# A change to a kernel

A Trainium2 kernel in raw Bass. Each change is traced through the code before it is run; then its result is given, and at the end why.

## The inputs

From the reference program:

~~~python
kernel_name = 'mk_macaron_d1_jaxref_r4_7e7b45'
_drawn_inputs = setup_inputs
def setup_inputs(seed: int=0):
    np.random.seed(seed)
    _w = jnp.asarray
    def _L0_attn_setup():
        import jax, jax.numpy as jnp
        import numpy as np
        DT = 0.01
        DAMP_MIN = 0.0005
        BATCH, SEQ, D_IN, N_STATE = (16, 512, 256, 128)
        key = jax.random.key(seed)
        k1, k2, k3, k4, k5 = jax.random.split(key, 5)
        u = jax.random.normal(k1, (BATCH, SEQ, D_IN), jnp.float32)
        A_real = jnp.minimum(jax.random.normal(k2, (N_STATE,), jnp.float32) * 0.1 - DAMP_MIN, -DAMP_MIN)
        A_imag = jax.random.normal(k3, (N_STATE,), jnp.float32)
        B = jax.random.normal(k4, (N_STATE, D_IN), jnp.float32) * 0.02
        C = jax.random.normal(k5, (D_IN, N_STATE), jnp.float32) * 0.02
        return {'u': u, 'A_real': A_real, 'A_imag': A_imag, 'B': B, 'C': C}
    _L0_attn_in = _L0_attn_setup()
    def _L0_ffn_setup():
        import jax, jax.numpy as jnp
        import numpy as np
        B, S, D, E, F = (2, 512, 256, 8, 1024)
        key = jax.random.key(seed)
        ks = jax.random.split(key, 4)
        return {'hidden_states': jax.random.normal(ks[0], (B, S, D), dtype=jnp.float32), 'Wr': jax.random.normal(ks[1], (D, E), dtype=jnp.float32) * (1.0 / np.sqrt(D)), 'W1': jax.random.normal(ks[2], (E, D, F), dtype=jnp.float32) * (1.0 / np.sqrt(D)), 'b1': jnp.zeros((E, F), dtype=jnp.float32), 'W2': jax.random.normal(ks[3], (E, F, D), dtype=jnp.float32) * (1.0 / np.sqrt(F)), 'b2': jnp.zeros((E, D), dtype=jnp.float32)}
    _L0_ffn_in = _L0_ffn_setup()
    _d = {'L0_attn_u': _L0_attn_in['u'], 'L0_attn_A_real': _L0_attn_in['A_real'], 'L0_attn_A_imag': _L0_attn_in['A_imag'], 'L0_attn_B': _L0_attn_in['B'], 'L0_attn_C': _L0_attn_in['C'], 'L0_ffn_Wr': _L0_ffn_in['Wr'], 'L0_ffn_W1': _L0_ffn_in['W1'], 'L0_ffn_b1': _L0_ffn_in['b1'], 'L0_ffn_W2': _L0_ffn_in['W2'], 'L0_ffn_b2': _L0_ffn_in['b2']}
    _x0 = _d['L0_attn_u']
    _d['L0_attn_u'] = jax.random.normal(jax.random.fold_in(jax.random.key(seed), 1), (1, 4096, 256), dtype=_x0.dtype)
    del _x0
    return _d
def setup_inputs(seed=0):
    import zlib
    import numpy as np
    out = dict(_drawn_inputs(seed))
    spreads = {'L0_ffn_b1': (0.0, 0.279), 'L0_ffn_b2': (0.0, 0.1)}
    factors = {}
    for name, (base, spread) in spreads.items():
        noise = np.random.default_rng([zlib.crc32(name.encode()), seed]).standard_normal(out[name].shape)
        drawn = base * np.exp(spread * noise) if base else spread * noise
        out[name] = jnp.asarray(drawn.astype(out[name].dtype))
    for name, factor in factors.items():
        out[name] = (out[name] * factor).astype(out[name].dtype)
    return out
~~~

## The kernel

This version passes the check below. Parts that the changes do not touch are left out, as marked.

~~~python
from contextlib import ExitStack
import concourse.bass as bass
from concourse import mybir
F32 = mybir.dt.float32
F16 = mybir.dt.float16
BF16 = mybir.dt.bfloat16
I32 = mybir.dt.int32
U32 = mybir.dt.uint32
U8 = mybir.dt.uint8
ALU = mybir.AluOpType
ACT = mybir.ActivationFunctionType
AX = mybir.AxisListType.X
ABSMAX = bass.bass_isa.ReduceOp.absmax
P = 128
T = 4096
D = 256
DC = D // P
E = 8
F = 1024
FC = F // P
N = 128
NJ = T // P
CH = 512
CT = CH // P
NC = T // CH
NT = NJ + E - 1
XS = 5
GR = 8
RING = 6
EPS = 1e-5
DT = 0.01
BIG = 8192.0
SX = 2.0 ** 10
TOP = 2.0 ** 14
HB = float(D)
EXPONENT = 0x7F800000
TINY = 1e-30
WE = DC * F
WB = 2 * WE * 2
LAG = 4
TURNS = NT // RING
AHEAD = 2
def hold(engine, held, sem, value):
    engine.wait_ge(sem, value)
    if not isinstance(value, int):
        engine.sem_inc(held, 1)
def tile(turn, k):
    turn, k = turn + k // RING, k % RING
    return turn * RING + k, k, turn
def over_tiles(engine, step):
    for k in range(RING):
        step(0, k)
    with engine.Fori(1, TURNS) as it:
        for k in range(RING):
            step(it, k)
    for k in range(NT - TURNS * RING):
        step(TURNS, k)
def chunk(turn, k):
    turn, k = turn + k // 2, k % 2
    return turn * 2 + k, k, turn
def before(q, end):
    return not isinstance(q, int) or q < end
def has(q, n):
    return not isinstance(q, int) or q >= n
class Chain:
    def __init__(self, engine, sem, held=None):
        self.engine, self.sem, self.held = engine, sem, held
        self.n = 0
        self.turns = 0
    def link(self, instruction):
        instruction.then_inc(self.sem, 1)
        self.n += 1
        hold(self.engine, self.held, self.sem, self.turns + self.n)
    def over_chunks(self, step):
        start = self.n
        step(0, 0)
        step(0, 1)
        first = self.n - start
        with self.engine.Fori(1, NC // 2 - 1) as it:
            self.turns, self.n = it * first, start
            step(it, 0)
            step(it, 1)
            assert self.n - start == first
        self.turns, self.n = 0, start + first * (NC // 2 - 1)
        step(NC // 2 - 1, 0)
        step(NC // 2 - 1, 1)
def macaron(nc, A):
    u, out = A["L0_attn_u"][0], A["out"][0]
    x1_dram = nc.dram_tensor("x_after_ffn1", [T, D], F32, kind="Internal").ap()
    rec_dram = {ph: nc.dram_tensor(f"records_{ph}", [T, 4], F32, kind="Internal").ap() for ph in (1, 2)}
    x2_dram = nc.dram_tensor("x_after_ssm", [T, D], F32, kind="Internal").ap()
    ctx = ExitStack()
    with ctx:
        def sb(name, shape, dt=F32):
            return ctx.enter_context(nc.sbuf_tensor(name, shape, dt))
        def sem(name):
            return ctx.enter_context(nc.semaphore(name))
        ARENA = 15872
# ... lines 99 to 104 left out
        earlier = sb("earlier", [P, P], BF16)
# ... lines 106 to 115 left out
        ev = sb("ev", [P, 24])
        turn = sb("turn", [P, 2, CH])
        back = sb("back", [P, 2, CH])
        rho = sb("rho", [P, 1])
        state = sb("state", [P, 2])
# ... lines 121 to 126 left out
        wscale = sb("wscale", [P, 2 * E])
# ... lines 128 to 135 left out
        eid = sb("eid", [P, NT], I32)
        def view(at, *shape, dt=F32):
            size = 1
            for s in shape:
                size *= s
            words = size // 2 if dt in (F16, BF16) else size
            assert at + words <= ARENA
            a = big[:, 2 * E * WB + 4 * at:2 * E * WB + 4 * (at + words)].bitcast(dt)
            names = "abcd"[:len(shape)]
            if len(shape) == 1:
                return a
            return a.rearrange("p (" + " ".join(names) + ") -> p " + " ".join(names),
                               **{n: s for n, s in zip(names, shape)})
# ... lines 149 to 151 left out
        sval = view(8192, NJ, 2, NT, dt=BF16)
        q1 = view(9472, NJ, NT, dt=BF16)
        onerow = view(10240, NJ, P, dt=BF16)
        rt = [view(14336 + 256 * k, E * NJ) for k in range(6)]
        hb = [view(k * 1024, FC, P) for k in range(2)]
        hs = [view(2048 + k * 1024, 2, FC, P, dt=F16) for k in range(2)]
        xg = [view(4096 + k * D, D) for k in range(RING)]
        xng = [view(5632 + k * D, D) for k in range(2)]
        xts = [view(6144 + k * 256, 2, DC, P, dt=F16) for k in range(2)]
        og = [view(6656 + k * D, D) for k in range(2)]
        b2b = view(7168, E * D)
        xs = [view(k * CT * D, CT, D) for k in range(XS)]
        uns = [view(5120 + k * CT * D, CT, D) for k in range(2)]
        uts = view(7168, DC, CH)
        xn3 = [view(8192 + k * CT * D, CT, D) for k in range(2)]
        xt3 = view(10240, DC, CH)
        mod = view(11264, 2, CH)
        aa = view(12288, 2, CH)
        zz = view(13312, 2, CH)
        hr = [view(14336 + k * CH, CH) for k in range(2)]
        spare = sb("spare", [P, 1])
        recf = sb("recf", [P, RING, 4])
        gidx = sb("gidx", [P, RING, 2], I32)
        sidx = sb("sidx", [P, RING], I32)
        stats = sb("stats", [P, 4, CT, 6])
        mv = sb("mv", [P, 4, CT, 2])
        ve = sb("ve", [P, 4, CT])
        nm = sb("nm", [P, 2, CT])
        rs = sb("rs", [P, 2, CT])
        nb = sb("nb", [P, 4, CT])
        bank = [ctx.enter_context(nc.psum_tensor(f"bank{k}", [P, 512], F32)) for k in range(8)]
# ... lines 183 to 189 left out
        dve_chain = sem("dve_chain")
        pool_chain = sem("pool_chain")
        pool_held, act_held, dve_held = sem("pool_held"), sem("act_held"), sem("dve_held")
        rho_in = sem("rho_in")
        rho_out = sem("rho_out")
        a_stats = sem("a_stats")
        a_nb = sem("a_nb")
        s_nb = sem("s_nb")
        s_zi = sem("s_zi")
        s_ai = sem("s_ai")
        s_nb3 = sem("s_nb3")
        a_xn = sem("a_xn")
        a_t = sem("a_t")
        a_xt = sem("a_xt")
        a_lg = sem("a_lg")
        a_lgsb = sem("a_lgsb")
        w_max = sem("w_max")
        w_all = sem("w_all")
        w_sc = sem("w_sc")
        w_hi = sem("w_hi")
        w_ws = sem("w_ws")
        w_lo = sem("w_lo")
        b1_max = sem("b1_max")
        b1_all = sem("b1_all")
        inv_done = sem("inv_done")
        S = {}
        for ph in (1, 2):
            S[ph] = {k: sem(f"{k}_{ph}") for k in (
                "diff exps onehot counts rec_ready rec_stored pos row rowused sorted_sb b2in gidx sidx xn turned "
                "xt_hi xt m1 gelu h_hi hsplit m2 o_chain o").split()}
            S[ph]["gath"] = [sem(f"gath{k}_{ph}") for k in range(RING)]
            S[ph]["scat"] = [sem(f"scat{k}_{ph}") for k in range(RING)]
        sx = [sem(f"s_load{k}") for k in range(XS)]
        s_store = [sem(f"s_store{k}") for k in range(XS)]
        s_stats, s_un, s_ut, s_uts, s_g, s_in, s_hr, s_y, s_x2, s_st3, s_xn3, s_t3, s_xt3, s_lg, s_lgsb = (
            sem(n) for n in ("s_stats s_un s_ut s_uts s_g s_in s_hr s_y s_x2 s_st3 s_xn3 s_t3 s_xt3 s_lg "
                             "s_lgsb").split())
        W1 = A["L0_ffn_W1"].rearrange("e (c p) f -> e p c f", p=P)
        W2 = A["L0_ffn_W2"].rearrange("e (c p) d -> e p c d", p=P)
# ... lines 229 to 231 left out
        ENTRY = NC // 2
        def in_slot(k):
            return len(range(k, NT, RING))
        def later(it):
            return not (isinstance(it, int) and it == 0)
        def at(q, n):
            return bass.ds(q * n, n)
        def weight_parts(e, which):
            a = big[:, bass.ds(e * (2 * WB) + which * WB, WB)].bitcast(F16)
            if which == 0:
                a = a.rearrange("p (h w) -> p h w", h=2)
            else:
                a = a.rearrange("p (f h d) -> p h f d", f=FC, h=2)
            return a[:, 0], a[:, 1]
        def raw(e, which):
            a = big[:, bass.ds(e * (2 * WB) + (which + LAG) * WB, WB)].bitcast(F32)
            return a if which == 0 else a.rearrange("p (f d) -> p f d", f=FC)
        braw = view(14336, D)
        craw = view(14592, DC, N)
        b1raw = view(14848, P)[0:E * FC]
        araw = sb("araw", [P, 2])
        NPAR = 6
        block = ctx.enter_context(nc.Block())
        @block.sync
        def _(sp):
            sp.dma_start(araw[:, 0:1], A["L0_attn_A_real"].unsqueeze(1)).then_inc(par_in, 16)
            sp.dma_start(araw[:, 1:2], A["L0_attn_A_imag"].unsqueeze(1)).then_inc(par_in, 16)
            sp.dma_start(braw, A["L0_attn_B"]).then_inc(par_in, 16)
            sp.dma_start(craw, A["L0_attn_C"].rearrange("(c p) n -> p c n", p=P)).then_inc(par_in, 16)
            sp.dma_start(wr[:], A["L0_ffn_Wr"].rearrange("(c p) e -> p c e", p=P)).then_inc(par_in, 16)
            sp.dma_start(b1raw, A["L0_ffn_b1"].rearrange("e (c p) -> (e c) p", p=P)).then_inc(par_in, 16)
            def load_x(turn, k):
                c, k, turn = chunk(turn, k)
                if has(c, 2):
                    sp.wait_ge(a_xn, c - 1)
                sp.dma_start(xc[k], u_chunks[bass.ds(c, 1)].squeeze(0)).then_inc(xload[k], 16)
            def load_weights(turn, k):
                e, k, turn = chunk(turn, k)
                for which, W in enumerate((W1, W2)):
                    sp.dma_start(big[:, bass.ds(e * (2 * WB) + (which + LAG) * WB, WB)].bitcast(F32)
                                 .rearrange("p (c f) -> p c f", c=W.shape[2]),
                                 W[bass.ds(e, 1)].squeeze(0)).then_inc(wload[2 * k + which], 16)
            def entry(turn, k):
                c = chunk(turn, k)[0]
                if before(c, NC - 1):
                    load_weights(turn, k + 1)
                if before(c, NC - 2):
                    load_x(turn, k + 2)
            load_x(0, 0)
            load_weights(0, 0)
            load_x(0, 1)
            Chain(sp, None).over_chunks(entry)
            def load_b2(ph):
                sp.wait_ge(S[ph]["sorted_sb"], 1)
                if ph == 1:
                    sp.wait_ge(w_lo, 2 * E)
                sp.dma_start(b2b, A["L0_ffn_b2"].rearrange("e d -> (e d)").partition_broadcast(P)) \
                    .then_inc(S[ph]["b2in"], 16)
            def store_records(ph):
                sp.wait_ge(S[ph]["rec_ready"], 1)
                sp.dma_start(rec_dram[ph].rearrange("(p j) k -> p j k", p=P), records[:]).then_inc(S[ph]["rec_stored"], 16)
            store_records(1)
            load_b2(1)
            for k in range(RING):
                sp.wait_ge(S[1]["scat"][k], 16 * in_slot(k))
            for c in range(XS):
                sp.dma_start(xs[c], x1_chunks[c]).then_inc(sx[c], 16)
            for c in range(NC):
                sp.wait_ge(s_x2, c + 1)
                sp.dma_start(x2_chunks[c], xs[c % XS]).then_inc(s_store[c % XS], 16)
                new = c - 1 + XS
                if c >= 1 and new < NC:
                    sp.wait_ge(s_store[new % XS], 16 * (new // XS))
                    sp.wait_ge(s_xn3, c)
                    sp.dma_start(xs[new % XS], x1_chunks[new]).then_inc(sx[new % XS], 16)
            store_records(2)
            load_b2(2)
            for k in range(RING):
                sp.wait_ge(S[2]["scat"][k], 16 * in_slot(k))
        @block.gpsimd
        def _(pool):
            chain = Chain(pool, pool_chain, pool_held)
            pool.iota(iota_i[:], [[1, P]], base=0, channel_multiplier=0).then_inc(iota_done, 1)
            pool.iota(part_i[:], [[0, 1]], base=0, channel_multiplier=1).then_inc(iota_done, 1)
            pool.memset(mhalf[:], -0.5).then_inc(iota_done, 1)
            hold(pool, pool_held, iota_done, 3)
            def inv_std(slot, means, to, ready, n, done):
                hold(pool, pool_held, ready, n)
                chain.link(pool.tensor_tensor(to, ve[:, slot, :], mhalf[:], ALU.pow))
                pool.tensor_tensor(nb[:, slot, :], means, to, ALU.mult).then_inc(done, 1)
            def entry_std(turn, k):
                c, k, turn = chunk(turn, k)
                if has(c, 2):
                    hold(pool, pool_held, a_xn, c - 1)
                inv_std(k, nmean[:, at(c, CT)], rstd[:, at(c, CT)], a_stats, c + 1, a_nb)
            def low_parts(turn, k):
                e, k, turn = chunk(turn, k)
                for which in range(2):
                    hi, lo = weight_parts(e, which)
                    hold(pool, pool_held, w_ws, 2 * e + which + 1)
                    pool.tensor_tensor(lo, raw(e, which), hi, ALU.subtract).then_inc(w_lo, 1)
            def entry(turn, k):
                c = chunk(turn, k)[0]
                if before(c, NC - 1):
                    entry_std(turn, k + 1)
                hold(pool, pool_held, w_max, 2 * c + 2)
                pool.partition_all_reduce(wall2[:, k, :], wmax2[:, k, :], P, ABSMAX).then_inc(w_all, 1)
                if has(c, 1):
                    low_parts(turn, k - 1)
            entry_std(0, 0)
            hold(pool, pool_held, rho_in, 1)
            pool.tensor_tensor(ev[:, 13:14], ev[:, 12:13], mhalf[:, 0:1], ALU.pow).then_inc(rho_out, 1)
            chain.over_chunks(entry)
            hold(pool, pool_held, b1_max, 1)
            pool.partition_all_reduce(b1all[:], b1max[:], P, ABSMAX).then_inc(b1_all, 1)
            low_parts(NC // 2 - 1, 1)
            def ffn(ph, src, dst):
                s = S[ph]
                table = src
                hold(pool, pool_held, s["sorted_sb"], 1)
                hold(pool, pool_held, s["rec_stored"], 16)
                if ph == 2:
                    for k in range(XS):
                        hold(pool, pool_held, s_store[k], 16 * len(range(k, NC, XS)))
                else:
                    hold(pool, pool_held, w_lo, 2 * E)
                def fetch(turn, k):
                    q, k, turn = tile(turn, k)
                    if has(q, RING):
                        hold(pool, pool_held, s["o"], q - RING + 1)
                    pool.tensor_copy(gidx[:, k, :], sorti[:, at(q, 1), 0:2].squeeze(1)).then_inc(s["gidx"], 1)
                    hold(pool, pool_held, s["gidx"], q + 1)
                    for to, source, index in ((xg[k], table, 0), (recf[:, k, :], rec_dram[ph], 1)):
                        pool.indirect_dma_start(to, None, source, bass.IndirectOffsetOnAxis(
                            ap=gidx[:, k, index:index + 1].bitcast(U32), axis=0)).then_inc(s["gath"][k], 16)
                def norm(turn, k):
                    q, k, turn = tile(turn, k)
                    if has(q, 2):
                        hold(pool, pool_held, s["turned"], q - 1)
                    hold(pool, pool_held, s["gath"][k], turn * 32 + 32)
                    pool.tensor_scalar(xng[k % 2], xg[k], recf[:, k, 0:1], recf[:, k, 1:2], ALU.add, ALU.mult) \
                        .then_inc(s["xn"], 1)
                def scatter(turn, k):
                    q, k, turn = tile(turn, k)
                    hold(pool, pool_held, s["o"], q + 1)
                    pool.tensor_copy(sidx[:, k:k + 1], sorti[:, at(q, 1), 2:3].squeeze(1)).then_inc(s["sidx"], 1)
                    hold(pool, pool_held, s["sidx"], q + 1)
                    pool.indirect_dma_start(dst, bass.IndirectOffsetOnAxis(ap=sidx[:, k:k + 1].bitcast(U32), axis=0),
                                            og[k % 2], None, bounds_check=T - 1, oob_is_err=False) \
                        .then_inc(s["scat"][k], 16)
                def step(turn, k):
                    q = tile(turn, k)[0]
                    if has(q, AHEAD):
                        norm(turn, k - AHEAD)
                    if has(q, RING):
                        scatter(turn, k - RING)
                    fetch(turn, k)
                over_tiles(pool, step)
                left = NT - TURNS * RING
                for k in range(left - AHEAD, left):
                    norm(TURNS, k)
                for k in range(left - RING, left):
                    scatter(TURNS, k)
            ffn(1, u, x1_dram)
            for c in range(-2, NC + 1):
                if 0 <= c < NC:
                    hold(pool, pool_held, s_zi, c + 1)
                    pool.tensor_tensor(aa[:, 1, :], zz[:, 1, :], back[:, 1, :], ALU.mult).then_inc(s_ai, 1)
                if c + 2 < NC:
                    n = c + 2
                    if n >= 2:
                        hold(pool, pool_held, s_un, n - 1)
                    inv_std(n % 2, nm[:, n % 2, :], rs[:, n % 2, :], s_stats, n + 1, s_nb)
                if c >= 1:
                    d = c - 1
                    if d >= 2:
                        hold(pool, pool_held, s_xn3, d - 1)
                    inv_std(2 + d % 2, nmean[:, d * CT:(d + 1) * CT], rstd[:, d * CT:(d + 1) * CT], s_st3, d + 1, s_nb3)
            ffn(2, x2_dram, out)
        @block.scalar
        def _(act):
            def normalise(slot, src, dst, scales, ready, n, done):
                hold(act, act_held, ready, n)
                for i in range(CT):
                    last = act.activation(dst[:, i, :], src[:, i, :], ACT.Identity, bias=nb[:, slot, i:i + 1],
                                          scale=scales(i))
                last.then_inc(done, 1)
            def entry_rows(turn, k):
                c, k, turn = chunk(turn, k)
                if has(c, 2):
                    hold(act, act_held, a_t, c - 1)
                normalise(k, xc[k], xnc[k], lambda i: rstd[:, bass.ds(c * CT + i, 1)], a_nb, c + 1, a_xn)
            def entry(turn, k):
                c = chunk(turn, k)[0]
                if before(c, NC - 1):
                    entry_rows(turn, k + 1)
                hold(act, act_held, a_t, c + 1)
                if has(c, 1):
                    hold(act, act_held, a_lg, c)
                for d in range(DC):
                    last = act.copy(xtc[:, d, :], bank[2 * k + d][:])
                last.then_inc(a_xt, 1)
                hold(act, act_held, w_sc, c + 1)
                for which in range(2):
                    hi, lo = weight_parts(c, which)
                    src = raw(c, which)
                    scale = wscale[:, bass.ds(c * 2 + which, 1)]
                    if has(c, 2):
                        hold(act, act_held, w_lo, 2 * c + which - LAG + 1)
                    act.activation(hi, src, ACT.Copy, scale=scale).then_inc(w_hi, 1)
                    hold(act, act_held, w_hi, 2 * c + which + 1)
                    act.activation(src, src, ACT.Copy, scale=scale).then_inc(w_ws, 1)
            entry_rows(0, 0)
            Chain(act, None).over_chunks(entry)
            def ffn(ph):
                s = S[ph]
                act.wait_ge(s["diff"], 1)
                act.activation(rt[1], rt[0], ACT.Exp).then_inc(s["exps"], 1)
                act.activation(spare[:], mhalf[:, 0:1], ACT.Gelu)
                act.wait_ge(s["sorted_sb"], 1)
                act.wait_ge(inv_done, 1)
                def step(turn, k):
                    q, k, turn = tile(turn, k)
                    e = act.value_load(eid[0:1, at(q, 1)], min_val=0, max_val=E - 1)
                    for half in range(2):
                        act.wait_ge(s["m1"], q * 2 + half + 1)
                        if half == 0 and (not isinstance(q, int) or q >= 2):
                            act.wait_ge(s["hsplit"], q * 2 - 2)
                        for f in range(half * 4, half * 4 + 4):
                            src = bank[2 * (k % 2) + half][:, (f % 4) * P:(f % 4 + 1) * P]
                            last = act.activation(hb[k % 2][:, f, :], src, ACT.Gelu,
                                                  bias=b1t[:, bass.ds(e * FC + f, 1)], scale=inv1[:, bass.ds(e, 1)])
                        last.then_inc(s["gelu"], 1)
                over_tiles(act, step)
            ffn(1)
            act.activation(spare[:], mhalf[:, 0:1], ACT.Exp)
            for c in range(-2, NC + 2):
                if c >= 2:
                    d3 = c - 2
                    if d3 >= 2:
                        act.wait_ge(s_t3, d3 - 1)
                    normalise(2 + d3 % 2, xs[d3 % XS], xn3[d3 % 2], lambda i: rstd[:, d3 * CT + i:d3 * CT + i + 1],
                              s_nb3, d3 + 1, s_xn3)
                if 0 <= c + 1 < NC:
                    act.wait_ge(s_ut, c + 2)
                    if c >= 0:
                        act.wait_ge(s_g, c + 1)
                    for d in range(DC):
                        last = act.copy(uts[:, d, :], bank[d][:])
                    last.then_inc(s_uts, 1)
                if c >= 2:
                    act.wait_ge(s_t3, d3 + 1)
                    if d3 >= 1:
                        act.wait_ge(s_lg, d3)
                    for d in range(DC):
                        last = act.copy(xt3[:, d, :], bank[2 + d][:])
                    last.then_inc(s_xt3, 1)
                if c + 2 < NC:
                    n = c + 2
# ... lines 491 to 495 left out
        def _(dve):
# ... lines 497 to 513 left out
            dve.tensor_reduce(b1max[:], b1t[:].rearrange("p (e c) -> p e c", c=FC), AX, ALU.max,
                              apply_absolute_value=True).then_inc(b1_max, 1)
            def row_stats(src, k, means, done):
                for i in range(CT):
                    last = dve.bn_stats(stats[:, k, i, :], src[:, i, :])
                link(last)
                for i in range(CT):
                    last = dve.bn_aggr(mv[:, k, i, :], stats[:, k, i, :])
                link(last)
                dve.tensor_scalar(means, mv[:, k, :, 0], -1.0, None, ALU.mult)
                dve.tensor_scalar(ve[:, k, :], mv[:, k, :, 1], EPS, None, ALU.add).then_inc(done, 1)
            def entry_stats(turn, k):
                c, k, turn = chunk(turn, k)
                dve.wait_ge(xload[k], turn * 16 + 16)
                if has(c, 2):
                    dve.wait_ge(a_nb, c - 1)
                row_stats(xc[k], k, nmean[:, at(c, CT)], a_stats)
            def entry_logits(turn, k):
                c, k, turn = chunk(turn, k)
                dve.wait_ge(a_lg, c + 1)
                dve.tensor_copy(logits[:, at(c, CT), :],
                                bank[6 + k][:, 0:CT * E].rearrange("p (i e) -> p i e", e=E)).then_inc(a_lgsb, 1)
            def entry(turn, k):
                c = chunk(turn, k)[0]
                if before(c, NC - 1):
                    entry_stats(turn, k + 1)
                for which in range(2):
                    dve.wait_ge(wload[2 * k + which], turn * 16 + 16)
                    dve.tensor_reduce(wmax2[:, k, which:which + 1],
                                      big[:, bass.ds(c * (2 * WB) + (which + LAG) * WB, WB)].bitcast(F32),
                                      AX, ALU.max, apply_absolute_value=True).then_inc(w_max, 1)
                if has(c, 1):
                    entry_logits(turn, k - 1)
                two = at(c, 2)
                dve.wait_ge(w_all, c + 1)
                link(dve.tensor_scalar(wall[:, two], wall2[:, k, :], TINY, None, ALU.max))
                link(dve.tensor_scalar(wpow[:, two].bitcast(I32), wall[:, two].bitcast(I32), EXPONENT, None,
                                       ALU.bitwise_and))
                link(dve.reciprocal(wscale[:, two], wpow[:, two]))
                dve.tensor_scalar(wscale[:, two], wscale[:, two], TOP, None, ALU.mult).then_inc(w_sc, 1)
            entry_stats(0, 0)
            col = lambda k: ev[:, k:k + 1]
            link(dve.tensor_scalar(ev[:, 0:2], araw[:], DT / 2, None, ALU.mult))
            dve.tensor_scalar(col(2), col(0), -1.0, 1.0, ALU.mult, ALU.add)
            dve.tensor_scalar(col(3), col(0), 1.0, None, ALU.add)
            link(dve.tensor_tensor(col(4), col(1), col(1), ALU.mult))
            dve.scalar_tensor_tensor(col(5), col(2), col(2), col(4), ALU.mult, ALU.add)
            link(dve.scalar_tensor_tensor(col(6), col(3), col(2), col(4), ALU.mult, ALU.subtract))
            dve.reciprocal(col(7), col(5))
            link(dve.tensor_tensor(col(8), col(2), col(3), ALU.add))
# ... lines 564 to 587 left out
            def readout():
                tmp = aa
                dve.tensor_scalar(tmp[:, 0, :], turn[:, 1, :], col(15), None, ALU.mult)
                link(dve.tensor_scalar(tmp[:, 1, :], turn[:, 0, :], col(15), None, ALU.mult))
                dve.scalar_tensor_tensor(back[:, 0, :], turn[:, 0, :], col(14), tmp[:, 0, :], ALU.mult, ALU.subtract)
                dve.scalar_tensor_tensor(back[:, 1, :], turn[:, 1, :], col(14), tmp[:, 1, :], ALU.mult, ALU.add)
                link(dve.memset(state[:], 0.0))
# ... lines 595 to 605 left out
            def route(ph):
# ... lines 607 to 622 left out
                dve.tensor_tensor(swap(onehot), rev[:].unsqueeze(1).to_broadcast([P, NJ, E]), over_e(first),
                                  ALU.is_equal).then_inc(s["onehot"], 1)
                dve.tensor_tensor(je(rt[0]), logits[:], over_e(top), ALU.subtract).then_inc(s["diff"], 1)
                if ph == 1:
                    product_scales()
# ... lines 628 to 683 left out
            def ffn(ph):
                s = S[ph]
                dve.wait_ge(s["sorted_sb"], 1)
                if ph == 1:
                    readout()
                dve.wait_ge(s["b2in"], 16)
                def expert(q):
                    return dve.value_load(eid[0:1, at(q, 1)], min_val=0, max_val=E - 1)
                def split_x(turn, k):
                    q, k, turn = tile(turn, k)
                    dve.wait_ge(s["turned"], q + 1)
                    if has(q, 2):
                        dve.wait_ge(s["m1"], q * 2 - 2)
                    src = bank[6 + k % 2][:, 0:DC * P].rearrange("p (c t) -> p c t", c=DC)
                    dve.tensor_scalar(xts[k % 2][:, 0], src, SX, None, ALU.mult).then_inc(s["xt_hi"], 1)
                    dve.wait_ge(s["xt_hi"], q + 1)
                    dve.scalar_tensor_tensor(xts[k % 2][:, 1], src, SX, xts[k % 2][:, 0], ALU.mult, ALU.subtract) \
                        .then_inc(s["xt"], 1)
                def split_h(turn, k):
                    q, k, turn = tile(turn, k)
                    e = expert(q)
                    if has(q, 2):
                        dve.wait_ge(s["m2"], q - 1)
                    for half in range(2):
                        f = slice(4 * half, 4 * half + 4)
                        dve.wait_ge(s["gelu"], q * 2 + half + 1)
                        sc = hscale[:, bass.ds(e, 1)]
                        dve.tensor_scalar(hs[k % 2][:, 0, f, :], hb[k % 2][:, f, :], sc, None, ALU.mult) \
                            .then_inc(s["h_hi"], 1)
                        dve.wait_ge(s["h_hi"], q * 2 + half + 1)
                        dve.scalar_tensor_tensor(hs[k % 2][:, 1, f, :], hb[k % 2][:, f, :], sc,
                                                 hs[k % 2][:, 0, f, :], ALU.mult, ALU.subtract).then_inc(s["hsplit"], 1)
                def result(turn, k):
                    _, before_k, before_turn = tile(turn, k - 2)
                    q, k, turn = tile(turn, k)
                    e = expert(q)
                    dve.wait_ge(s["m2"], q + 1)
                    if has(q, 2):
                        dve.wait_ge(s["scat"][before_k], before_turn * 16 + 16)
                    o, acc = og[k % 2], bank[4 + k % 2]
                    i2 = inv2[:, bass.ds(e, 1)]
                    dve.scalar_tensor_tensor(o, acc[:, D:2 * D], i2, b2b[:, bass.ds(e * D, D)], ALU.mult, ALU.add) \
                        .then_inc(s["o_chain"], 1)
                    dve.wait_ge(s["o_chain"], q * 2 + 1)
                    dve.scalar_tensor_tensor(o, acc[:, 0:D], i2, o, ALU.mult, ALU.add).then_inc(s["o_chain"], 1)
                    dve.wait_ge(s["o_chain"], q * 2 + 2)
                    dve.scalar_tensor_tensor(o, o, recf[:, k, 2:3], xg[k], ALU.mult, ALU.add).then_inc(s["o"], 1)
                def step(turn, k):
                    q = tile(turn, k)[0]
                    if not isinstance(q, int) or q + 2 < NT:
                        split_x(turn, k + 2)
                    if not isinstance(q, int) or q + 1 < NT:
                        split_h(turn, k + 1)
                    result(turn, k)
                split_x(0, 0)
                split_x(0, 1)
                split_h(0, 0)
                over_tiles(dve, step)
            route(1)
            ffn(1)
            for c in range(-2, NC + 3):
                if c >= 3:
                    b = c - 3
                    dve.wait_ge(s_lg, b + 1)
                    dve.tensor_copy(logits[:, b * CT:(b + 1) * CT, :],
                                    bank[5][:, 0:CT * E].rearrange("p (i e) -> p i e", e=E)).then_inc(s_lgsb, 1)
                if 0 <= c < NC:
                    g = bank[4]
                    dve.wait_ge(s_g, c + 1)
                    dve.tensor_tensor(mod[:, 0, :], g[:], turn[:, 0, :], ALU.mult)
                    dve.scalar_tensor_tensor(mod[:, 1, :], g[:], -1.0, turn[:, 1, :], ALU.mult, ALU.mult) \
                        .then_inc(s_in, 1)
                    dve.wait_ge(s_in, c + 1)
                    dve.tensor_tensor_scan(zz[:, 1, :], rho[:].to_broadcast([P, CH]), mod[:, 1, :],
                                           state[:, 1:2], ALU.mult, ALU.add).then_inc(s_zi, 1)
                    link(dve.tensor_tensor_scan(zz[:, 0, :], rho[:].to_broadcast([P, CH]), mod[:, 0, :], state[:, 0:1],
                                                ALU.mult, ALU.add))
                    dve.wait_ge(s_zi, c + 1)
                    zr, zi = zz[:, 0, CH - 1:CH], zz[:, 1, CH - 1:CH]
                    cl, sl = turn[:, 0, CH - 1:CH], turn[:, 1, CH - 1:CH]
                    dve.tensor_tensor(ev[:, 20:21], zi, sl, ALU.mult)
                    dve.tensor_tensor(ev[:, 21:22], zr, sl, ALU.mult)
                    link(dve.tensor_tensor(aa[:, 0, :], zz[:, 0, :], back[:, 0, :], ALU.mult))
                    dve.scalar_tensor_tensor(state[:, 0:1], zr, cl, ev[:, 20:21], ALU.mult, ALU.subtract)
                    dve.scalar_tensor_tensor(state[:, 1:2], zi, cl, ev[:, 21:22], ALU.mult, ALU.add)
                    if c >= 2:
                        dve.wait_ge(s_y, c - 1)
                    dve.wait_ge(s_ai, c + 1)
                    dve.tensor_tensor(hr[c % 2], aa[:, 0, :], aa[:, 1, :], ALU.subtract).then_inc(s_hr, 1)
                    dve.wait_ge(s_hr, c + 1)
                if c + 2 < NC:
                    n = c + 2
                    dve.wait_ge(sx[n % XS], 16 * (n // XS) + 16)
                    if n >= 2:
                        dve.wait_ge(s_nb, n - 1)
                    row_stats(xs[n % XS], n % 2, nm[:, n % 2, :], s_stats)
                if 1 <= c <= NC:
                    b = c - 1
# ... lines 782 to 789 left out
                    row_stats(xs[b % XS], 2 + b % 2, nmean[:, b * CT:(b + 1) * CT], s_st3)
            dve.wait_ge(s_lgsb, NC)
            route(2)
            ffn(2)
        @block.tensor
        def _(pe):
# ... lines 796 to 800 left out
            pe.transpose(bank[5][:, 0:E * FC], b1raw, ident[0:E * FC, 0:E * FC]).then_inc(par_t, 1)
            def turn_rows(src, banks, done):
                for d in range(DC):
                    for i in range(CT):
                        last = pe.transpose(banks[d][:, i * P:(i + 1) * P], src[:, i, d * P:(d + 1) * P], ident[:])
                last.then_inc(done, 1)
            def route_logits(src, dst, done):
                for i in range(CT):
                    for d in range(DC):
                        last = pe.matmul(dst[:, i * E:(i + 1) * E], src[:, d, i * P:(i + 1) * P], wr[:, d, :],
                                         start=(d == 0), stop=(d == DC - 1))
                last.then_inc(done, 1)
            def entry(turn, k):
                c = chunk(turn, k)[0]
                pe.wait_ge(a_xn, c + 1)
                if has(c, 2):
                    pe.wait_ge(a_xt, c - 1)
                turn_rows(xnc[k], bank[2 * k:2 * k + 2], a_t)
                pe.wait_ge(a_xt, c + 1)
                if has(c, 2):
                    pe.wait_ge(a_lgsb, c - 1)
                route_logits(xtc, bank[6 + k][:, 0:CT * E], a_lg)
            Chain(pe, None).over_chunks(entry)
            def route(ph):
                s = S[ph]
                onehot = rt[3][:, 0:E * NJ // 2].bitcast(BF16)
                pe.wait_ge(s["onehot"], 1)
                pe.matmul(bank[5][:, 0:256], earlier[:], onehot, start=True, stop=True)
                pe.matmul(bank[5][:, 256:512], ones[:], onehot, start=True, stop=True).then_inc(s["counts"], 1)
                pe.wait_ge(s["pos"], 1)
                for g in range(NJ // GR):
                    pe.wait_ge(s["row"], g + 1)
                    for i in range(GR):
                        j = GR * g + i
                        last = pe.matmul(bank[4][:, 0:2 * NT], onerow[:, j, :], sval[:, j, :, :].rearrange("p a b -> p (a b)"),
                                         start=(j == 0), stop=(j == NJ - 1))
                    last.then_inc(s["rowused"], 1)
                pe.wait_ge(s["sorted_sb"], 1)
            def ffn(ph):
                s = S[ph]
                def turn_tile(turn, k):
                    q, k, turn = tile(turn, k)
                    pe.wait_ge(s["xn"], q + 1)
                    if has(q, 2):
                        pe.wait_ge(s["xt"], q - 1)
                    for d in range(DC):
                        last = pe.transpose(bank[6 + k % 2][:, d * P:(d + 1) * P], xng[k % 2][:, d * P:(d + 1) * P],
                                            ident[:])
                    last.then_inc(s["turned"], 1)
                def expert(q):
                    e = pe.value_load(eid[0:1, at(q, 1)], min_val=0, max_val=E - 1)
                    return pe.snap(e * (2 * WB))
# ... lines 853 to 887 left out
                def step(turn, k):
                    q = tile(turn, k)[0]
                    w = expert(q)
                    if not isinstance(q, int) or q + 1 < NT:
                        w_next = expert(q + 1)
                    if not isinstance(q, int) or q + 2 < NT:
                        turn_tile(turn, k + 2)
                    if not isinstance(q, int) or q + 1 < NT:
                        product1(turn, k + 1, w_next)
                    product2(turn, k, w)
                turn_tile(0, 0)
                turn_tile(0, 1)
                product1(0, 0, expert(0))
                over_tiles(pe, step)
            route(1)
            ffn(1)
            for c in range(-1, NC + 2):
                if 0 <= c < NC:
                    pe.wait_ge(s_uts, c + 1)
                    if c >= 1:
                        pe.wait_ge(s_in, c)
                    for d in range(DC):
                        last = pe.matmul(bank[4][:], bt[:, d, :], uts[:, d, :], start=(d == 0), stop=(d == DC - 1))
                    last.then_inc(s_g, 1)
                if c + 1 < NC:
                    n = c + 1
                    pe.wait_ge(s_un, n + 1)
                    if n >= 1:
                        pe.wait_ge(s_uts, n)
                    turn_rows(uns[n % 2], bank[0:2], s_ut)
                if c >= 2:
                    b = c - 2
                    pe.wait_ge(s_xn3, b + 1)
                    if b >= 1:
                        pe.wait_ge(s_xt3, b)
                    turn_rows(xn3[b % 2], bank[2:4], s_t3)
                if 1 <= c <= NC:
                    b = c - 1
                    pe.wait_ge(s_hr, b + 1)
                    if b >= 1:
                        pe.wait_ge(s_x2, b)
                    for i in range(CT):
                        last = pe.matmul(bank[6 + i // 2][:, (i % 2) * D:(i % 2 + 1) * D],
                                         hr[b % 2][:, i * P:(i + 1) * P], ct[:], start=True, stop=True)
                    last.then_inc(s_y, 1)
                if c >= 2:
                    b = c - 2
                    pe.wait_ge(s_xt3, b + 1)
                    if b >= 1:
                        pe.wait_ge(s_lgsb, b)
                    route_logits(xt3, bank[5][:, 0:CT * E], s_lg)
            route(2)
            ffn(2)
INPUTS = ("L0_attn_u L0_attn_A_real L0_attn_A_imag L0_attn_B L0_attn_C L0_ffn_Wr L0_ffn_W1 L0_ffn_b1 L0_ffn_W2 "
          "L0_ffn_b2").split()
def kernel(**inputs):
    import concourse.bacc as bacc
    import numpy as np
    from concourse.bass_utils import run_bass_kernel_spmd
    nc = bacc.Bacc("TRN2", target_bir_lowering=False, num_devices=1)
    arrays = {name: np.ascontiguousarray(inputs[name]) for name in INPUTS}
    aps = {name: nc.dram_tensor(name, a.shape, F32, kind="ExternalInput").ap() for name, a in arrays.items()}
    aps["out"] = nc.dram_tensor("out", (1, T, D), F32, kind="ExternalOutput").ap()
    macaron(nc, aps)
    return run_bass_kernel_spmd(nc, [arrays], core_ids=[0]).results[0]["out"]
~~~

## The check

Each version is built for the chip and then run in the instruction-level simulator with its race detector on. The run must end, and the outputs must be finite and agree with the reference within bounds. A version can fail by a data race, a semaphore race, a deadlock, NaN or inf, wrong values, a read of memory that it has not written, or a refusal by the build. The simulator fills memory that was never written with NaN and refuses most reads of bytes that still belong to an earlier tile. The race detector takes semaphore waits and drains, with what follows from them, as order. Queue order serves between TensorE's matmuls and transposes, except in the row-tile case below; on another engine it does not order a compute instruction's write after an earlier compute instruction's read, whatever the distance. It also counts as data races, when nothing orders them, two engines on one PSUM bank and 32-partition quadrant, reads included; two matmuls from different row tiles of one tiling mode into one bank and quadrant; and two Pool instructions in which different Q7 cores both read or both write the same 16 partitions, the cores being counted from each operand's start partition. A wait on an engine's compute instruction covers its earlier compute instructions. Most reads of SBUF or PSUM bytes last written under another tensor's name are refused, padding included.

## Change 1, to the kernel above

~~~diff
--- before.py
+++ after.py
@@ -24,6 +24,7 @@
 CT = CH // P
 NC = T // CH
 NT = NJ + E - 1
+LATE = 4
 XS = 5
 GR = 8
 RING = 6
@@ -169,6 +170,7 @@
         aa = view(12288, 2, CH)
         zz = view(13312, 2, CH)
         hr = [view(14336 + k * CH, CH) for k in range(2)]
+        gs = view(15360, CH)
         spare = sb("spare", [P, 1])
         recf = sb("recf", [P, RING, 4])
         gidx = sb("gidx", [P, RING, 2], I32)
@@ -196,7 +198,8 @@
         a_nb = sem("a_nb")
         s_nb = sem("s_nb")
         s_zi = sem("s_zi")
-        s_ai = sem("s_ai")
+        s_zr = sem("s_zr")
+        s_ar = sem("s_ar")
         s_nb3 = sem("s_nb3")
         a_xn = sem("a_xn")
         a_t = sem("a_t")
@@ -209,6 +212,9 @@
         w_hi = sem("w_hi")
         w_ws = sem("w_ws")
         w_lo = sem("w_lo")
+        w_lo_dve = sem("w_lo_dve")
+        s_gs = sem("s_gs")
+        s_mi = sem("s_mi")
         b1_max = sem("b1_max")
         b1_all = sem("b1_all")
         inv_done = sem("inv_done")
@@ -243,6 +249,8 @@
             else:
                 a = a.rearrange("p (f h d) -> p h f d", f=FC, h=2)
             return a[:, 0], a[:, 1]
+        def pool_splits(k, which):
+            return {(0, 0): 0, (1, 0): 1, (1, 1): 2}.get((k, which))
         def raw(e, which):
             a = big[:, bass.ds(e * (2 * WB) + (which + LAG) * WB, WB)].bitcast(F32)
             return a if which == 0 else a.rearrange("p (f d) -> p f d", f=FC)
@@ -284,7 +292,8 @@
             def load_b2(ph):
                 sp.wait_ge(S[ph]["sorted_sb"], 1)
                 if ph == 1:
-                    sp.wait_ge(w_lo, 2 * E)
+                    sp.wait_ge(w_lo, 3 * E // 2)
+                    sp.wait_ge(w_lo_dve, E // 2)
                 sp.dma_start(b2b, A["L0_ffn_b2"].rearrange("e d -> (e d)").partition_broadcast(P)) \
                     .then_inc(S[ph]["b2in"], 16)
             def store_records(ph):
@@ -327,8 +336,11 @@
             def low_parts(turn, k):
                 e, k, turn = chunk(turn, k)
                 for which in range(2):
+                    n = pool_splits(k, which)
+                    if n is None:
+                        continue
                     hi, lo = weight_parts(e, which)
-                    hold(pool, pool_held, w_ws, 2 * e + which + 1)
+                    hold(pool, pool_held, w_ws, turn * 3 + n + 1)
                     pool.tensor_tensor(lo, raw(e, which), hi, ALU.subtract).then_inc(w_lo, 1)
             def entry(turn, k):
                 c = chunk(turn, k)[0]
@@ -354,7 +366,8 @@
                     for k in range(XS):
                         hold(pool, pool_held, s_store[k], 16 * len(range(k, NC, XS)))
                 else:
-                    hold(pool, pool_held, w_lo, 2 * E)
+                    hold(pool, pool_held, w_lo, 3 * E // 2)
+                    hold(pool, pool_held, w_lo_dve, E // 2)
                 def fetch(turn, k):
                     q, k, turn = tile(turn, k)
                     if has(q, RING):
@@ -395,13 +408,18 @@
             ffn(1, u, x1_dram)
             for c in range(-2, NC + 1):
                 if 0 <= c < NC:
-                    hold(pool, pool_held, s_zi, c + 1)
-                    pool.tensor_tensor(aa[:, 1, :], zz[:, 1, :], back[:, 1, :], ALU.mult).then_inc(s_ai, 1)
+                    hold(pool, pool_held, s_zr, c + 1)
+                    pool.tensor_tensor(aa[:, 0, :], zz[:, 0, :], back[:, 0, :], ALU.mult).then_inc(s_ar, 1)
                 if c + 2 < NC:
                     n = c + 2
                     if n >= 2:
                         hold(pool, pool_held, s_un, n - 1)
                     inv_std(n % 2, nm[:, n % 2, :], rs[:, n % 2, :], s_stats, n + 1, s_nb)
+                if 0 <= c + 1 < NC:
+                    hold(pool, pool_held, s_gs, c + 2)
+                    if c >= 0:
+                        hold(pool, pool_held, s_zi, c + 1)
+                    pool.tensor_tensor(mod[:, 1, :], gs, turn[:, 1, :], ALU.mult).then_inc(s_mi, 1)
                 if c >= 1:
                     d = c - 1
                     if d >= 2:
@@ -436,11 +454,15 @@
                     hi, lo = weight_parts(c, which)
                     src = raw(c, which)
                     scale = wscale[:, bass.ds(c * 2 + which, 1)]
+                    n = pool_splits(k, which)
                     if has(c, 2):
-                        hold(act, act_held, w_lo, 2 * c + which - LAG + 1)
+                        if n is None:
+                            hold(act, act_held, w_lo_dve, turn)
+                        else:
+                            hold(act, act_held, w_lo, turn * 3 + n - 2)
                     act.activation(hi, src, ACT.Copy, scale=scale).then_inc(w_hi, 1)
-                    hold(act, act_held, w_hi, 2 * c + which + 1)
-                    act.activation(src, src, ACT.Copy, scale=scale).then_inc(w_ws, 1)
+                    if n is not None:
+                        act.activation(src, src, ACT.Copy, scale=scale).then_inc(w_ws, 1)
             entry_rows(0, 0)
             Chain(act, None).over_chunks(entry)
             def ffn(ph):
@@ -466,6 +488,12 @@
             ffn(1)
             act.activation(spare[:], mhalf[:, 0:1], ACT.Exp)
             for c in range(-2, NC + 2):
+                if 0 <= c < NC:
+                    act.wait_ge(s_g, c + 1)
+                    if c >= 1:
+                        act.wait_ge(s_mi, c)
+                        act.wait_ge(s_in, c)
+                    act.copy(gs, bank[4][:]).then_inc(s_gs, 1)
                 if c >= 2:
                     d3 = c - 2
                     if d3 >= 2:
@@ -544,6 +572,11 @@
                                       AX, ALU.max, apply_absolute_value=True).then_inc(w_max, 1)
                 if has(c, 1):
                     entry_logits(turn, k - 1)
+                if k == 1:
+                    hi, lo = weight_parts(c - 1, 1)
+                    dve.wait_ge(w_hi, 2 * c)
+                    dve.scalar_tensor_tensor(lo, raw(c - 1, 1), wscale[:, bass.ds(c * 2 - 1, 1)], hi,
+                                             ALU.mult, ALU.subtract).then_inc(w_lo_dve, 1)
                 two = at(c, 2)
                 dve.wait_ge(w_all, c + 1)
                 link(dve.tensor_scalar(wall[:, two], wall2[:, k, :], TINY, None, ALU.max))
@@ -741,35 +774,34 @@
                 over_tiles(dve, step)
             route(1)
             ffn(1)
-            for c in range(-2, NC + 3):
-                if c >= 3:
-                    b = c - 3
+            for c in range(-2, NC + LATE):
+                if c >= LATE:
+                    b = c - LATE
                     dve.wait_ge(s_lg, b + 1)
                     dve.tensor_copy(logits[:, b * CT:(b + 1) * CT, :],
                                     bank[5][:, 0:CT * E].rearrange("p (i e) -> p i e", e=E)).then_inc(s_lgsb, 1)
                 if 0 <= c < NC:
-                    g = bank[4]
-                    dve.wait_ge(s_g, c + 1)
-                    dve.tensor_tensor(mod[:, 0, :], g[:], turn[:, 0, :], ALU.mult)
-                    dve.scalar_tensor_tensor(mod[:, 1, :], g[:], -1.0, turn[:, 1, :], ALU.mult, ALU.mult) \
-                        .then_inc(s_in, 1)
+                    dve.wait_ge(s_gs, c + 1)
+                    dve.tensor_tensor(mod[:, 0, :], gs, turn[:, 0, :], ALU.mult).then_inc(s_in, 1)
                     dve.wait_ge(s_in, c + 1)
+                    dve.tensor_tensor_scan(zz[:, 0, :], rho[:].to_broadcast([P, CH]), mod[:, 0, :], state[:, 0:1],
+                                           ALU.mult, ALU.add).then_inc(s_zr, 1)
+                    dve.wait_ge(s_mi, c + 1)
                     dve.tensor_tensor_scan(zz[:, 1, :], rho[:].to_broadcast([P, CH]), mod[:, 1, :],
                                            state[:, 1:2], ALU.mult, ALU.add).then_inc(s_zi, 1)
-                    link(dve.tensor_tensor_scan(zz[:, 0, :], rho[:].to_broadcast([P, CH]), mod[:, 0, :], state[:, 0:1],
-                                                ALU.mult, ALU.add))
+                    dve.wait_ge(s_zr, c + 1)
                     dve.wait_ge(s_zi, c + 1)
                     zr, zi = zz[:, 0, CH - 1:CH], zz[:, 1, CH - 1:CH]
                     cl, sl = turn[:, 0, CH - 1:CH], turn[:, 1, CH - 1:CH]
                     dve.tensor_tensor(ev[:, 20:21], zi, sl, ALU.mult)
                     dve.tensor_tensor(ev[:, 21:22], zr, sl, ALU.mult)
-                    link(dve.tensor_tensor(aa[:, 0, :], zz[:, 0, :], back[:, 0, :], ALU.mult))
-                    dve.scalar_tensor_tensor(state[:, 0:1], zr, cl, ev[:, 20:21], ALU.mult, ALU.subtract)
-                    dve.scalar_tensor_tensor(state[:, 1:2], zi, cl, ev[:, 21:22], ALU.mult, ALU.add)
+                    link(dve.tensor_tensor(aa[:, 1, :], zz[:, 1, :], back[:, 1, :], ALU.mult))
+                    dve.scalar_tensor_tensor(state[:, 0:1], zr, cl, ev[:, 20:21], ALU.mult, ALU.add)
+                    dve.scalar_tensor_tensor(state[:, 1:2], zi, cl, ev[:, 21:22], ALU.mult, ALU.subtract)
                     if c >= 2:
                         dve.wait_ge(s_y, c - 1)
-                    dve.wait_ge(s_ai, c + 1)
-                    dve.tensor_tensor(hr[c % 2], aa[:, 0, :], aa[:, 1, :], ALU.subtract).then_inc(s_hr, 1)
+                    dve.wait_ge(s_ar, c + 1)
+                    dve.tensor_tensor(hr[c % 2], aa[:, 0, :], aa[:, 1, :], ALU.add).then_inc(s_hr, 1)
                     dve.wait_ge(s_hr, c + 1)
                 if c + 2 < NC:
                     n = c + 2
@@ -901,21 +933,27 @@
                 over_tiles(pe, step)
             route(1)
             ffn(1)
-            for c in range(-1, NC + 2):
+            for c in range(-1, NC + 3):
                 if 0 <= c < NC:
                     pe.wait_ge(s_uts, c + 1)
                     if c >= 1:
-                        pe.wait_ge(s_in, c)
+                        pe.wait_ge(s_gs, c)
                     for d in range(DC):
                         last = pe.matmul(bank[4][:], bt[:, d, :], uts[:, d, :], start=(d == 0), stop=(d == DC - 1))
                     last.then_inc(s_g, 1)
+                if c >= 3:
+                    b = c - 3
+                    pe.wait_ge(s_xt3, b + 1)
+                    if b >= 1:
+                        pe.wait_ge(s_lgsb, b)
+                    route_logits(xt3, bank[5][:, 0:CT * E], s_lg)
                 if c + 1 < NC:
                     n = c + 1
                     pe.wait_ge(s_un, n + 1)
                     if n >= 1:
                         pe.wait_ge(s_uts, n)
                     turn_rows(uns[n % 2], bank[0:2], s_ut)
-                if c >= 2:
+                if 2 <= c < NC + 2:
                     b = c - 2
                     pe.wait_ge(s_xn3, b + 1)
                     if b >= 1:
@@ -930,12 +968,6 @@
                         last = pe.matmul(bank[6 + i // 2][:, (i % 2) * D:(i % 2 + 1) * D],
                                          hr[b % 2][:, i * P:(i + 1) * P], ct[:], start=True, stop=True)
                     last.then_inc(s_y, 1)
-                if c >= 2:
-                    b = c - 2
-                    pe.wait_ge(s_xt3, b + 1)
-                    if b >= 1:
-                        pe.wait_ge(s_lgsb, b)
-                    route_logits(xt3, bank[5][:, 0:CT * E], s_lg)
             route(2)
             ffn(2)
 INPUTS = ("L0_attn_u L0_attn_A_real L0_attn_A_imag L0_attn_B L0_attn_C L0_ffn_Wr L0_ffn_W1 L0_ffn_b1 L0_ffn_W2 "
~~~

### Trace

1. The diff in order.
   - `LATE = 4`; `gs = view(15360, CH)` in the arena.
   - Semaphores: `s_ai` gives way to `s_zr`, `s_ar`; new `w_lo_dve`, `s_gs`, `s_mi`.
   - `pool_splits(k, which)` numbers three of four weight splits per pair of experts.
   - sp `load_b2` and pool `ffn`: final waits become `w_lo` 12 and `w_lo_dve` 4.
   - Pool `low_parts`: skips (0,1), waits on `w_ws` at `turn * 3 + n + 1`.
   - Pool scan loop: takes `aa[:, 0]` instead of `aa[:, 1]`, and also `mod[:, 1]` from `gs`.
   - ACT `entry`: new reuse waits, the wait on `w_hi` removed, in-place scaling only when `n is not None`.
   - ACT scan loop: copies `bank[4]` to `gs`.
   - DVE `entry`: makes one low part itself when `k == 1`.
   - DVE scan loop: reads `gs`, flipped signs, logits one trip later.
   - PE scan loop: bank 4 waits on `s_gs`; `route_logits` one trip later and moved up.

2. `gs` space. 15360 + 512 = 15872 = `ARENA`, so the assert holds exactly. `hr` ends at 14336 + 1024 = 15360, so there is no overlap with it. `rt[4]` and `rt[5]` (15360 to 15872) share the bytes. `route(2)` on DVE comes after DVE has waited for its own `s_in` 8 and for `s_mi` 8, which cover both readers of `gs`. All are views of `big`, so one name. Closed.

3. Signs. Before, `mod[:, 1]` was -g·turn1; now it is g·turn1, so zi and `state[:, 1]` are negated. `state0`: zr·cl - zi·sl becomes zr·cl + zi'·sl, and the code has ALU.add. `state1`: zi'·cl - zr·sl, and the code has ALU.subtract. `hr`: aa0 - aa1 becomes aa0 + aa1, as written. The starting state is zero by `dve.memset(state[:], 0.0)`. The values agree.

4. Weight split counts. Per turn `w_ws` and `w_lo` rise by 3, so 4 turns give 12 = `3 * E // 2`; `w_lo_dve` gives 4 = `E // 2`. Pool at turn 0: e=0 waits 1, e=1 waits 2 and 3. Turn 3: 10, 11, 12. All reachable.

5. Reuse of the raw slots. Raw of (e, which) lies at slot 2e + which + 4, which is the part slot of expert e+2. ACT at c=2, which=0 waits `w_lo` at 3 + 0 - 2 = 1, pool's split (0,0). At c=2, which=1 it waits `w_lo_dve` at 1, DVE's split of (0,1). At c=3 it waits 2 and 3. At c=7: 3·3 + 1 - 2 = 8 and 9, the splits of expert 5. Each wait names the reader of the overwritten slot.

6. DVE's own split. At c=1 it waits `w_hi` 2, meaning hi of (0,0) and (0,1) are done. It reads `raw(0, 1)`, never scaled in place because `n is None`, and the column `wscale[c * 2 - 1]` = 1, which is (0,1). The scale is a reciprocal of a power of two times 2^14, so raw·scale is exact and the result matches the former one. Does it hang? ACT's entry 0 needs `w_sc` 1, which DVE gave in its entry 0. No cycle.

7. ACT's weight pair. The lines now run without a gap:
   `act.activation(hi, src, ACT.Copy, scale=scale).then_inc(w_hi, 1)`
   `if n is not None:`
   `act.activation(src, src, ACT.Copy, scale=scale).then_inc(w_ws, 1)`
   The first reads `src` over 8192 bytes per partition; the second writes the same bytes. The removed `hold(act, act_held, w_hi, 2 * c + which + 1)` made the write wait for the read to finish. Does anything else order them? The `w_lo` hold stands in front of the first activation, and only from c=2 on. The `w_sc` hold stands before both. No drain, no link lies between. Both are on ACT, where by the check's rules queue order does not order a write after an earlier read. The Trainium skill calls ScalarE's queue strict FIFO but also says back-to-back ACTIVATEs overlap by about 93 ns, so issue order gives no completion.
   At c=0, which=0: n = 0, the write to `raw(0, 0)` happens with the read by hi unordered. At c=1 it happens for both halves. Expert 0's second half escapes, since n is None there. In the loop it repeats on every turn. This is a write-after-read data race present on every schedule.

8. Scan loop, remaining hazards.
   - `gs`: ACT at c=1 waits `s_mi` 1 and `s_in` 1, covering pool's and DVE's reads.
   - Bank 4: PE at c=1 waits `s_gs` 1, ACT's read; DVE no longer reads it.
   - `mod[:, 1]`: pool writes trip c+1 after `s_zi` c+1.
   - `mod[:, 0]` and `zz`: DVE waited `s_zr` and `s_zi`; pool's read of `zz[:, 0]` is covered by `s_ar`.
   - `aa[:, 0]`: pool waits `s_zr` c+1, issued after DVE's `s_hr` c wait, so the earlier `hr` read is over.
   - Pool's operands are all SBUF, so `gs` avoids the PSUM restriction.

9. Deadlock by trips. c=-1: PE turns chunk 0, ACT fills `uts`. c=0: PE `s_g` 1, ACT `s_gs` 1, pool (at the end of its trip -1) `s_mi` 1, DVE zr, then zi; pool's trip 0 gives `s_ar` 1, DVE gives `s_hr` 1. Middle, c=3: PE makes `s_g` 4, then `route_logits` of b=0 on `s_xt3` 1, which ACT gave in its trip 2; ACT's trip 3 waits `s_lg` 1 for `xt3`. At c=4 PE waits `s_lgsb` 1, from DVE's trip 4. Last: PE reaches c=10 with b=7, DVE c=11 with b=7, ACT c=9 with d3=7. `2 <= c < NC + 2` keeps the `xn3` turns at 8. No cycle appears. `product1`, `product2`, and most of `route` are left out, and no finding rests on them.

10. Weighing. Signs, counts, space and the scan loop's handshakes hold. The one fault is step 7: the first expert's first weight half already has an in-place write to bytes that the preceding ACT instruction reads, with the only ordering wait deleted. It is met in the entry phase and does not depend on schedule. The forecast is a data race on the raw weight bytes.

Verdict before the run: it fails with a data race (chance of passing: 5 in 100).

### Result

The version passed the check.

## Why change 1 passed

A near version failed with a data race:

~~~text
PsumBankConflict: PSUM bank conflict (core 0): Activation READ(bank4) and the earlier DVE READ(bank4) both use PSUM bank 4, partitions 0-31, and nothing orders them: the earlier instruction is DVE instruction #637 and engine Activation is only synchronized with DVE instructions through #636.
Prior Instruction I-5652 : DVE TensorTensor wait:S[s_g]>=1 out=[dt.float32@weights_arena_set+44032:[[48640, 128], [1, 512]]] in=[dt.float32@bank4_set:[[512, 128], [1, 512]], dt.float32@turn_set:[[1024, 128], [1, 512]]] op=AluOpType.mult  update:S[s_in]++1
[cut]
~~~

From that version to this one:

~~~diff
--- before.py
+++ after.py
@@ -493,4 +493,5 @@
                     if c >= 1:
                         act.wait_ge(s_mi, c)
+                        act.wait_ge(s_in, c)
                     act.copy(gs, bank[4][:]).then_inc(s_gs, 1)
                 if c >= 2:
@@ -781,7 +782,6 @@
                                     bank[5][:, 0:CT * E].rearrange("p (i e) -> p i e", e=E)).then_inc(s_lgsb, 1)
                 if 0 <= c < NC:
-                    g = bank[4]
-                    dve.wait_ge(s_g, c + 1)
-                    dve.tensor_tensor(mod[:, 0, :], g[:], turn[:, 0, :], ALU.mult).then_inc(s_in, 1)
+                    dve.wait_ge(s_gs, c + 1)
+                    dve.tensor_tensor(mod[:, 0, :], gs, turn[:, 0, :], ALU.mult).then_inc(s_in, 1)
                     dve.wait_ge(s_in, c + 1)
                     dve.tensor_tensor_scan(zz[:, 0, :], rho[:].to_broadcast([P, CH]), mod[:, 0, :], state[:, 0:1],
@@ -938,5 +938,4 @@
                     pe.wait_ge(s_uts, c + 1)
                     if c >= 1:
-                        pe.wait_ge(s_in, c)
                         pe.wait_ge(s_gs, c)
                     for d in range(DC):
~~~

The place most likely to break is PSUM bank 4, the input product that both halves of `mod` need. In the near version DVE read it directly after `dve.wait_ge(s_g, c + 1)`, while ACT copied it to `gs` after its own wait on `s_g`. One increment released both readers. The message names that pair: Activation READ(bank4) against DVE instruction #637, which waits `S[s_g]>=1` and updates `s_in`, on partitions 0-31. By the check's rule two engines on one bank and quadrant conflict, reads included; the PSUM page of the Trainium skill says the same of the chip.

Here DVE waits at `dve.wait_ge(s_gs, c + 1)` and reads `gs` in SBUF, so in this loop ACT is bank 4's only reader and PE's rewrite needs only `pe.wait_ge(s_gs, c)`. Since DVE now reads `gs`, `act.wait_ge(s_in, c)` keeps the next copy from overwriting it early, beside `s_mi` for Pool's read. In the starting kernel DVE alone read the bank, and PE waited on `s_in`.

The two adjacent ACT activations, a read of `src` and then its in-place scaling, drew no report. The printed lines show no wait between them, and no printed rule explains the silence. A likely reason is that the second instruction itself reads the same bytes, in the same pattern and on the same queue; this is not run separately.

The trace in hindsight. Step 7 went wrong. It quoted `act.activation(src, src, ACT.Copy, scale=scale).then_inc(w_ws, 1)` behind the activation that reads `src`, and called the pair a race "on every schedule". It had the lines right: the hold on `w_hi` is gone and no wait replaces it. It assumed that the check's sentence on a write after an earlier read reaches an in-place instruction that follows with the same access pattern on the same engine. The pass shows that this pair is not reported; the printed sentence, taken literally, says otherwise, so the code alone supported a suspicion and not near certainty. What the code did show is that the writer also reads those same bytes in the same order, a case worth separating from a plain overwrite.

Step 10 repeats the error. Step 8 closed the real risk correctly: bank 4 has one reader, and `s_mi` and `s_in` guard `gs`. The counts in steps 4, 5 and 9 hold on recount.

To carry over. When a PSUM result gains a second consumer on another engine, check that one engine alone reads the bank or that waits order its readers, and that every reader of the SBUF copy is waited for before the next copy. Hold a same-engine, same-pattern in-place rewrite as a doubtful race under this checker, not a certain one.
